# A change to a kernel

A Trainium2 kernel in raw Bass. Each change is traced through the code before it is run; then its result is given, and at the end why.

## The inputs

From the reference program:

~~~python
kernel_name = 'mk_hybrid_d1_jaxref_r8_d1f7bb'
~~~

The reference program's inputs, by name, type and shape:

~~~text
L0_attn_a_x: float32 [32, 256, 128]
L0_attn_a_Wq: float32 [128, 128]
L0_attn_a_bq: float32 [128]
L0_attn_a_Wk: float32 [128, 128]
L0_attn_a_bk: float32 [128]
L0_attn_a_Wv: float32 [64, 128]
L0_attn_a_bv: float32 [64]
L0_attn_a_Wqv: float32 [512, 128]
L0_attn_a_bqv: float32 [512]
L0_attn_a_Ws: float32 [1, 40]
L0_attn_a_bs: float32 [1]
L0_attn_a_Wf: float32 [128, 128]
L0_attn_a_bf: float32 [128]
L0_attn_a_Wr1: float32 [256, 128]
L0_attn_a_br1: float32 [256]
L0_attn_a_Wr2: float32 [128, 256]
L0_attn_a_br2: float32 [128]
L0_attn_a_g1: float32 [128]
L0_attn_a_b1: float32 [128]
L0_attn_a_g2: float32 [128]
L0_attn_a_b2: float32 [128]
L0_attn_b_W_q: float32 [128, 128]
L0_attn_b_W_k: float32 [128, 128]
L0_attn_b_W_v: float32 [128, 128]
L0_attn_b_W_o: float32 [128, 128]
L0_attn_b_beta_param: float32 [16]
L0_ffn_W1: float32 [8, 512, 128]
L0_ffn_b1: float32 [8, 512]
L0_ffn_W2: float32 [8, 128, 512]
L0_ffn_b2: float32 [8, 128]
~~~

## The kernel

This version passes the check below. Parts that the changes do not touch are left out, as marked.

~~~python
import concourse.bass as bass
import concourse.mybir as mybir
from contextlib import ExitStack
F32 = mybir.dt.float32
BF16 = mybir.dt.bfloat16
ALU = mybir.AluOpType
ACT = mybir.ActivationFunctionType
AX = mybir.AxisListType
P = 128
NB, T = 32, 256
NT = T // P
H, HD, R, QK = 16, 8, 8, 32
RD = R * HD
NPART = 3
SROWS = NPART * NPART * HD
MROW = 96
KROWS = MROW + NPART
# ... lines 18 to 23 left out
def active(j, u, lag, total=NB):
    return not isinstance(j, int) or 0 <= 2 * j + u - lag < total
def pair(j, u, lag):
    return j + (u - lag) // 2, (u - lag) % 2
# ... lines 28 to 36 left out
def apart(eng, spare):
    eng.sem_inc(spare, 1)
# ... lines 39 to 41 left out
    def sem(name):
        return ctx.enter_context(nc.semaphore(f"{prefix}_{name}"))
    return sb, sem
def attention_a(nc, d):
    ctx = ExitStack()
    with ctx:
        def sb(name, shape, dt=F32):
            return ctx.enter_context(nc.sbuf_tensor(name, shape, dt))
        def sem(name):
            return ctx.enter_context(nc.semaphore(name))
# ... lines 52 to 83 left out
        parts = [sb(f"a_parts{i}", [P, 2, NPART, T], BF16) for i in range(2)]
        q_st = [sb(f"a_q_st{i}", [P, H, T], BF16) for i in range(2)]
# ... lines 86 to 89 left out
        mpart = sb("a_mpart", [P, NT, 2, NPART, H // 2], BF16)
        mt = [sb(f"a_mt{i}", [NPART * H // 2, T], BF16) for i in range(2)]
# ... lines 92 to 107 left out
        mt_ps = qk_ps[0:NPART * H // 2, 0:T // 2].bitcast(BF16)
        spare = sem("a_spare")
# ... lines 110 to 114 left out
        ffn_b_in = sem("a_ffn_b_in")
        ffn_in = [sem(f"a_ffn_in{i}") for i in range(2)]
        ffn_p = sem("a_ffn_p")
        ffn_d = sem("a_ffn_d")
        ffn_out = sem("a_ffn_out")
        blank = sem("a_blank")
        fold_p = sem("a_fold_p")
        folded = sem("a_folded")
        x_in = sem("a_x_in")
        stats_d = sem("a_stats_d")
        mv_d = sem("a_mv_d")
        norm_d = sem("a_norm_d")
        y_d = sem("a_y_d")
        z_d = sem("a_z_d")
        z_t = sem("a_z_t")
        xn_d = sem("a_xn_d")
        qk_p = sem("a_qk_p")
# ... lines 132 to 138 stand in the diff
        maxed = sem("a_maxed")
# ... lines 140 to 146 stand in the diff
        pv = sem("a_pv")
        ov_d = sem("a_ov_d")
        post = sem("a_post")
        cexp_d = sem("a_cexp_d")
        prod_d = sem("a_prod_d")
        ao_d = sem("a_ao_d")
# ... lines 153 to 162 stand in the diff
        N_LOAD, N_LOAD_V = 4, 8
        FOLD_AT = range(1, 1 + NG // 2)
        block = ctx.enter_context(nc.Block())
        @block.sync
        def _(sp):
            def load_weights():
                for dst, src in ((ident[:, :], d["ident"]), (cols[:, :], d["a_cols"]),
                                 (w_q[:, :], d["a_Wq"]), (w_k[:, :], d["a_Wk"])):
                    sp.dma_start(dst, src).then_inc(loaded, 16)
                for dst, src in ((w_v[:, 0:RD], d["a_Wv_t"]), (b_v[:, 0:RD], d["a_bv_b"]),
                                 (w_qv[:, :, :], d["a_Wqv"].rearrange("(c p) f -> p c f", p=P)),
                                 (w_vn[:, :], d["a_Wv"]),
                                 (s_qv[:, :, :], d["a_sel_qv"].rearrange("(c p) f -> p c f", p=P)),
                                 (s_v[:, :], d["a_sel_v"]),
                                 (b_qv[:, :, :], d["a_bqv_b"].rearrange("(c p) f -> p c f", p=P)),
                                 (b_vr[:, :], d["a_bv_r"])):
                    sp.dma_start(dst, src).then_inc(loaded_v, 16)
# ... lines 180 to 189 left out
                sp.wait_ge(ffn_d, q + 1)
                if q:
                    sp.wait_ge(ffn_out, q * 32)
                for c in range(2):
                    sp.dma_start(d["folded"].rearrange("(q g c) p f -> q c p g f", g=2, c=2)[q, c],
                                 ffn[q % 2][:, :, :]).then_inc(ffn_out, 16)
            def body(j, u):
                n = 2 * j + u
                i = u
                if active(j, u, -1):
                    if not isinstance(j, int) or n >= 1:
                        sp.wait_ge(z_d, n * NT)
                        apart(sp, spare)
                    if not isinstance(j, int) or n >= 0:
                        sp.wait_ge(x_in, (n + 1) * 16)
                        apart(sp, spare)
                    at = pair(j, u, -1)
# ... lines 207 to 222 stand in the diff
                    sp.wait_ge(y_out, n * 16)
                    apart(sp, spare)
                    at = pair(j, u, 0)
# ... lines 226 to 233 stand in the diff
                    sp.dma_start(parts_dram[i].rearrange("c p t -> p c t"),
                                 parts[i][:, :, :, :].rearrange("p q c t -> p (q c) t")).then_inc(parts_out, 16)
                if active(j, u, 0):
                    sp.wait_ge(parts_out, (n + 1) * 16)
                    apart(sp, spare)
                    if isinstance(j, int) and n < 2:
                        sp.wait_ge(zeros_d, 2 * (n + 1))
                    for half_ in range(2):
                        hs = slice(half_ * H // 2, (half_ + 1) * H // 2)
                        if not isinstance(j, int) or n >= 2:
                            sp.wait_ge(shifted, (n - 2) * H + (half_ + 1) * H // 2)
                            apart(sp, spare)
# ... lines 246 to 258 stand in the diff
                    apart(sp, spare)
                    sp.wait_ge(ao_out, (n - 3) * 16)
                    apart(sp, spare)
                    sp.dma_start(ao_dram[at[0], at[1]], ao[1 - i][:, :, :]).then_inc(ao_out, 16)
                if isinstance(j, int) and n in FOLD_AT:
                    store_ffn(n - 1)
            pipeline(sp, body, ahead=1)
            sp.wait_ge(y_out, NB * 16)
            sp.wait_ge(ao_out, NB * 16)
            sp.wait_ge(ffn_out, NG * 16)
        @block.gpsimd
        def _(pool):
            pool.memset(half[:, :], -0.5).then_inc(half_d, 1)
            pool.wait_ge(half_d, 1)
            def body(j, u):
                n = 2 * j + u
                i = u
                if active(j, u, 3):
# ... lines 277 to 280 left out
                    pool.tensor_tensor(
                        prod[:, :, :].rearrange("p g (r e) -> p g r e", r=R),
                        ov[o][:, :, 0:RD].rearrange("p g (r e) -> p g r e", r=R),
                        wgt[:, :, :].unsqueeze(3).broadcast_to([P, H * NT, R, HD]), ALU.mult).then_inc(prod_d, 1)
# ... lines 285 to 314 left out
                if isinstance(j, int) and 0 <= n < 2:
                    pool.memset(k_st[i][MROW:P, :, :], 1.0).then_inc(ones_d, 1)
# ... lines 317 to 319 left out
        def _(act):
            act.wait_ge(loaded, N_LOAD * 16)
            act.mul(b_qs[:, :], cols[:, 0:1], HD ** -0.5).then_inc(folded, 1)
# ... lines 323 to 331 left out
            def body(j, u):
                n = 2 * j + u
                i = u
                for s in range(H):
# ... lines 336 to 339 left out
                    if s == 4 and active(j, u, 0):
                        act.wait_ge(qk_p, n + 1)
                        act.activation(qk[i][:, 0, :], qk_ps[:, 0:T], ACT.Identity, scale=HD ** -0.5,
                                       bias=b_qs[:, 0:1]).then_inc(qk_d, 1)
                        act.activation(qk[i][:, 1, :], qk_ps[:, T:2 * T], ACT.Identity,
                                       bias=cols[:, 1:2]).then_inc(qk_d, 1)
                    if s == 0 and isinstance(j, int) and n in FOLD_AT:
                        act.wait_ge(ffn_p, n)
                        if n > 2:
                            act.wait_ge(ffn_out, (n - 2) * 32)
                        act.copy(ffn[(n - 1) % 2][:, :, :].rearrange("p g f -> p (g f)"), zv_ps[:, :]
                                 ).then_inc(ffn_d, 1)
                    if s == 9 and isinstance(j, int) and n == 0:
                        values_weights()
                    for half_ in range(2):
                        if s == MT_AT[half_] and active(j, u, 1):
# ... lines 356 to 363 stand in the diff
                        act.wait_ge(shifted, b * H + h + 1)
                        if h >= 4 or not isinstance(j, int) or b >= 1:
                            act.wait_ge(pv, b * H + h - 3)
                        act.activation(prob[h % 4][:, :, :].rearrange("p a b -> p (a b)"), t_ps[h % 2][:, :],
                                       ACT.Exp).then_inc(exped, 1)
                    lag, g = (lag, h // 2 - 1) if h >= 2 else (lag + 1, H // 2 - 1)
                    b = n - lag
                    if h % 2 == 0 and active(j, u, lag):
                        act.wait_ge(pv, b * H + 2 * g + 2)
                        if g == 0 and (not isinstance(j, int) or b >= 2):
                            act.wait_ge(prod_d, b - 1)
                        act.copy(ov[(i + lag) % 2][:, 4 * g:4 * g + 4, :],
                                 o_ps[g % 2][:, 0:4 * VC].rearrange("p (g c) -> p g c", g=4)[:, :, 0:CQ]
                                 ).then_inc(ov_d, 1)
                    if s == 15 and active(j, u, 2):
                        act.wait_ge(post, (n - 2) * POST + 5)
# ... lines 380 to 384 left out
        def _(pe):
# ... lines 386 to 398 left out
            def fold(q):
# ... lines 400 to 402 left out
                pe.wait_ge(ffn_in[q % 2], (q // 2 + 1) * 32)
                for g in range(2):
                    at = 2 * g * P
                    for c in range(NI):
                        pe.matmul(zv_ps[:, at:at + P], w1[q % 2][:, g, c, :], w2[q % 2][:, g, c, :],
                                  start=c == 0, stop=c == NI - 1)
                    at += P
                    for c in range(NI):
                        pe.matmul(zv_ps[:, at:at + P], b1[:, 2 * q + g, c:c + 1].broadcast_to([P, P]),
                                  w2[q % 2][:, g, c, :], start=c == 0, stop=False)
                    mm = pe.matmul(zv_ps[:, at:at + P], one_row[:, :], b2[:, 2 * q + g, :], start=False, stop=True)
                mm.then_inc(ffn_p, 1)
            def body(j, u):
                n = 2 * j + u
                i = u
                def score_unit(s, t):
# ... lines 419 to 425 stand in the diff
                        for hh in range(2):
                            mm = pe.matmul(s_ps[t][:, hh * T:(hh + 1) * T],
                                           q_st[o][0:MROW, 2 * g + hh, t * P:(t + 1) * P],
                                           k_st[o][0:MROW, 2 * g + hh, :], start=True, stop=True)
                        mm.then_inc(score, 1)
                for s in range(H):
                    if s == 0 and isinstance(j, int) and n in FOLD_AT:
                        pe.wait_ge(v_d, n)
                        fold(n - 1)
                    if s == 9 and isinstance(j, int) and n == 0:
                        values_weights()
                    if s == 1 and active(j, u, 0):
                        if isinstance(j, int) and n in FOLD_AT:
                            pe.wait_ge(ffn_d, n)
                        pe.wait_ge(z_d, (n + 1) * NT)
                        if not isinstance(j, int) or n >= 1:
# ... lines 442 to 445 left out
                    if s == 3 and active(j, u, 0):
                        pe.wait_ge(xn_d, n + 1)
                        if not isinstance(j, int) or n >= 2:
                            pe.wait_ge(mt_d, 2 * (n - 1))
# ... lines 450 to 456 left out
                    score_unit(s, 0)
                    for half_ in range(2):
                        if s == MT_AT[half_] and active(j, u, 1):
                            b = n - 1
                            pe.wait_ge(mp_d, b * MP + 4 * (half_ + 1))
                            pe.wait_ge(qk_d, min(n + 1, NB) * 2 if isinstance(j, int) else (n + 1) * 2)
                            if half_ or not isinstance(j, int) or b >= 1:
                                pe.wait_ge(mt_d, 2 * b + half_)
                            for t in range(NT):
                                mm = pe.transpose(mt_ps[:, t * P:(t + 1) * P],
                                                  mpart[:, t, half_, :, :].rearrange("p a h -> p (a h)"),
                                                  ident16[:, :])
                            mm.then_inc(mt_p, 1)
                    lag, h = (1, s - OFF) if s >= OFF else (2, s + H - OFF)
                    if active(j, u, lag):
                        b, o = n - lag, (i + lag) % 2
# ... lines 473 to 479 stand in the diff
                            mm = pe.matmul(t_ps[h % 2][:, c * T:(c + 1) * T],
                                           k_st[o][0:KROWS, h, c * P:(c + 1) * P], q_st[o][0:KROWS, h, :],
                                           start=True, stop=True)
                        mm.then_inc(shifted, 1)
                    score_unit(s, 1)
                    lag, h = (lag, h - 1) if h else (lag + 1, H - 1)
                    if active(j, u, lag):
                        b, o = n - lag, (i + lag) % 2
                        g = h // 2
                        pe.wait_ge(exped, b * H + h + 1)
                        if h == 0:
                            pe.wait_ge(v_d, b + 1)
                        if h % 2 == 0 and (g >= 2 or not isinstance(j, int) or b >= 1):
                            pe.wait_ge(ov_d, b * (H // 2) + g - 1)
                        for t in range(NT):
                            for c in range(NT):
# ... lines 496 to 501 left out
        def _(dve):
            def stack_zeros(i):
                dve.memset(k_st[i][64:MROW, :, :], 0.0).then_inc(zeros_d, 1)
                dve.memset(q_st[i][64:MROW, :, :], 0.0).then_inc(zeros_d, 1)
# ... lines 506 to 511 left out
            def body(j, u):
# ... lines 513 to 524 left out
                def split_max(half_, k):
                    b = n - 1
                    hs = slice(half_ * H // 2, (half_ + 1) * H // 2)
                    high, mid, low = (mpart[:, :, half_, c, :] for c in range(NPART))
                    if k:
                        dve.wait_ge(mp_d, b * MP + 4 * half_ + k)
                    else:
                        dve.wait_ge(maxed, b * H + 8 * (half_ + 1))
                        if later(2):
                            dve.wait_ge(mt_p, 2 * (b - 1) + half_ + 1)
                    step = (lambda: dve.tensor_copy(high, nmax[:, :, hs]),
                            lambda: dve.tensor_tensor(nrest[:, :, hs], nmax[:, :, hs], high, ALU.subtract),
                            lambda: dve.tensor_copy(mid, nrest[:, :, hs]),
                            lambda: dve.tensor_tensor(low, nrest[:, :, hs], mid, ALU.subtract))[k]
# ... lines 539 to 562 left out
                def weigh(k, b, o):
                    def wide(a):
                        return a[:, :].unsqueeze(2).broadcast_to([P, H * NT, R])
# ... lines 566 to 574 left out
                    step = (
                        lambda: dve.reciprocal(inv[:, :], ov[o][:, :, CS]),
                        lambda: dve.tensor_tensor(comp[:, :, :], ov[o][:, :, CC:CS], wide(inv), ALU.mult),
                        lambda: dve.tensor_tensor(
                            by_head(comp2), by_head(comp), vp[o][:, :, CQ:CQ + H].rearrange("p i h -> p h i")
                            .unsqueeze(3).broadcast_to([P, H, NT, R]), ALU.add),
# ... lines 581 to 620 left out
                if active(j, u, 0):
# ... lines 622 to 627 left out
                    dve.tensor_tensor(vp[i][:, :, :], zv_ps[:, 0:NT * VC].rearrange("p (i c) -> p i c", i=NT),
                                      b_v[:, :].unsqueeze(1).broadcast_to([P, NT, VC]), ALU.add).then_inc(v_d, 1)
# ... lines 630 to 632 left out
def dense(nc, d):
    ctx = ExitStack()
    with ctx:
        sb, sem = memory(nc, ctx, "b")
# ... lines 637 to 649 left out
        yb, z, on = two("yb", [P, C, P]), two("z", [P, C, P]), two("on", [P, C * P])
# ... lines 651 to 656 left out
        spare = sem("spare")
# ... lines 658 to 681 left out
        later = lambda j, n, k: not isinstance(j, int) or n >= k
# ... lines 683 to 685 left out
        def _(sp):
# ... lines 687 to 694 left out
            def body(j, u):
                n, i = 2 * j + u, u
                if has(j, u, -1):
                    at = pair(j, u, -1)
# ... lines 699 to 715 left out
                if has(j, u, 1):
                    at = pair(j, u, 1)
# ... lines 718 to 726 left out
                if has(j, u, 3):
                    sp.wait_ge(x2_d, n - 2)
                    apart(sp, spare)
                    at = pair(j, u, 3)
# ... lines 731 to 736 left out
        def _(pool):
# ... lines 738 to 746 left out
            rows = lambda a: a[:, :].unsqueeze(1).broadcast_to([P, C, P])
            def body(j, u):
# ... lines 749 to 754 left out
                if has(j, u, 2):
# ... lines 756 to 762 left out
                    pool.tensor_tensor(xb[i][:, :, :], x1[i][:, :, :],
                                       wc[i][:, 1, :].unsqueeze(1).broadcast_to([P, C, P]), ALU.add
# ... lines 765 to 919 left out
def attention_b(nc, d):
    ctx = ExitStack()
    with ctx:
        sb, sem = memory(nc, ctx, "c")
        SEG = 64
        NS = T // SEG
        HV = H * HD
        MW = HV + H
        VP = 2 * 2 * (HD + 1)
        WIN = 96
        VW = VP * (H // 2 - 1) + WIN
        ST = 8
# ... lines 932 to 951 left out
        parts = two("parts", [P, 2, NPART, T], BF16)
        q_st, k_st = two("q_st", [P, H, T], BF16), two("k_st", [P, H, T], BF16)
# ... lines 954 to 963 left out
        mpart = sb("mpart", [P, NT, 2, NPART, H // 2], BF16)
        mt = [sb(f"mt{i}", [NPART * H // 2, T], BF16) for i in range(2)]
# ... lines 966 to 968 left out
        xt, x3, xb, x4 = (two(a, [P, NT, P]) for a in ("xt", "x3_", "xb", "x4_"))
        z4, z4t = sb("z4", [P, NT, P]), sb("z4t", [P, T])
        bank = [ctx.enter_context(nc.psum_tensor(f"c_bank{i}", [P, 512], F32)) for i in range(6)]
        ps_a, ps_b, ps_c, s_ps = *bank[0:3], bank[3:5]
        t_ps = bank[5][:, 0:T]
        o_ps = ctx.enter_context(nc.psum_tensor("c_o_bank", [P, NT, 512], F32))
        mt_ps = ps_a[0:NPART * H // 2, 0:T // 2].bitcast(BF16)
        spare, loaded, loaded_late = sem("spare"), sem("loaded"), sem("loaded_late")
        const_d, beta_d = sem("const_d"), sem("beta_d")
        mask_d = sem("mask_d")
        zeros_d, ones_d = sem("zeros_d"), sem("ones_d")
        x_in, xt_in, wc_in = sem("x_in"), sem("xt_in"), sem("wc_in")
        stat_d = [sem(f"stat_d{i}") for i in range(2)]
        mv_d = [sem(f"mv_d{i}") for i in range(2)]
        norm_d = [sem(f"norm_d{i}") for i in range(2)]
        z_d, zt_p, zt_d = sem("z_d"), sem("zt_p"), sem("zt_d")
# ... lines 985 to 991 stand in the diff
        sk_p, sk_d = sem("sk_p"), sem("sk_d")
        mem_p = sem("mem_p")
        mz_d = sem("mz_d")
        read_p = sem("read_p")
        read_d = sem("read_d")
# ... lines 997 to 1003 stand in the diff
        at_p, at_d = sem("at_p"), sem("at_d")
        wo_p, x3_d, xb_d = sem("wo_p"), sem("x3_d"), sem("xb_d")
        z4_d, z4_p, z4t_d, g_p, x4_d, x4_out = (sem(a) for a in ("z4_d", "z4_p", "z4t_d", "g_p", "x4_d", "x4_out"))
        USES_A = [(at_d, 2, 3), (kq_d, 2, 0), (mt_d, 2, 1)]
        USES_B = [(zt_d, 1, 0), (x3_d, 1, 3), (vs_d, 2, 0), (z4t_d, 1, 3), (x4_d, 1, 3)]
        def free(eng, uses, k, j, u):
            n = 2 * j + u
            if not isinstance(j, int):
                s, per, lag = uses[k - 1]
                eng.wait_ge(s, (n - lag - (k == 0) + 1) * per)
                return
            for m, (s, per, lag) in enumerate(uses):
                done = min(n - lag - (m >= k) + 1, NB)
                if done > 0:
                    eng.wait_ge(s, done * per)
# ... lines 1019 to 1027 stand in the diff
                                                                        e=HD + 1)[:, :, :, p]
        def turn(s):
            return (1, s - OFF) if s >= OFF else (2, s + ST - OFF)
        def before(lag, g):
            return (lag, g - 1) if g else (lag + 1, ST - 1)
        block = ctx.enter_context(nc.Block())
        @block.sync
        def _(sp):
            def load_weights():
                for dst, src in ((ident[:, :], d["ident"]),
                                 (w_kq[:, :, :].rearrange("p a f -> p (a f)"), d["b_Wkq_t"]),
                                 (w_v[:, :], d["b_Wv_t"])):
                    sp.dma_start(dst, src).then_inc(loaded, 16)
                for dst, src in ((causal32[:, :], d["causal"]), (diag[:, :], d["diag"]), (w_o[:, :], d["b_Wo_t"]),
                                 (beta[:, 0:1], d["b_beta"])):
# ... lines 1043 to 1054 stand in the diff
                        sp.wait_ge(x_in, (n + 2) * 16)
                        apart(sp, spare)
                    if later(j, n, 0):
                        sp.wait_ge(z_d, (n + 1) * NT)
                        apart(sp, spare)
                    sp.dma_start(x[i][:, :, :], x_dram[at[0], at[1]]).then_inc(x_in, 16)
                if isinstance(j, int) and n == -2:
                    load_weights()
                if active(j, u, 2):
                    at = pair(j, u, 2)
                    sp.wait_ge(xt_in, (n - 2) * 16)
                    apart(sp, spare)
                    sp.wait_ge(wc_in, (n - 2) * 16)
                    apart(sp, spare)
                    if later(j, n, 4):
                        sp.wait_ge(x3_d, n - 3)
                        apart(sp, spare)
                        sp.wait_ge(g_p, n - 3)
                        apart(sp, spare)
                        sp.wait_ge(xb_d, n - 3)
                        apart(sp, spare)
                    sp.dma_start(xt[i][:, :, :], x_dram[at[0], at[1]]).then_inc(xt_in, 16)
                    sp.dma_start(wc[i][:, :, :].rearrange("p a f -> p (a f)"), wc_dram[at[0]]).then_inc(wc_in, 16)
                def stack(h2):
                    hs = slice(h2 * H // 2, (h2 + 1) * H // 2)
                    if later(j, n, 2):
                        sp.wait_ge(shifted, (n - 2) * ST + (h2 + 1) * ST // 2)
                        apart(sp, spare)
                    for a in range(NPART):
# ... lines 1084 to 1094 stand in the diff
                    sp.dma_start(parts_dram[i].rearrange("c p t -> p c t"),
                                 parts[i][:, :, :, :].rearrange("p q c t -> p (q c) t")).then_inc(parts_out, 16)
                    sp.wait_ge(parts_out, (n + 1) * 16)
                    apart(sp, spare)
# ... lines 1099 to 1108 stand in the diff
                    sp.wait_ge(x4_d, n - 2)
                    apart(sp, spare)
                    sp.wait_ge(x4_out, (n - 3) * 16)
                    apart(sp, spare)
                    sp.dma_start(out_dram[at[0], at[1]], x4[1 - i][:, :, :]).then_inc(x4_out, 16)
            pipeline(sp, body, ahead=2)
            sp.wait_ge(x4_out, NB * 16)
        @block.gpsimd
        def _(pool):
            def const(k, ins):
                ins.then_inc(const_d, 1)
                pool.wait_ge(const_d, k)
            def value_consts(i):
                const(3 + 7 * i, pool.memset(uv[i][:, :, :], 0.0))
                const(4 + 7 * i, pool.memset(uv[i][0:SEG, :, HV:MW], 1.0))
                const(5 + 7 * i, pool.memset(vb[i][:, :, :], 0.0))
                for t in range(NT):
                    for h2 in range(2):
                        const(6 + 7 * i + 2 * t + h2, pool.memset(value_part(vb[i], t, h2)[:, :, :, HD:], 1.0))
            const(1, pool.memset(half[:, :], -0.5))
            const(2, pool.memset(skn[:, :, :], 0.0))
            def stack_ones(i):
                pool.memset(k_st[i][MROW:P, :, :], 1.0).then_inc(ones_d, 1)
# ... lines 1132 to 1138 left out
            def body(j, u):
                n, i = 2 * j + u, u
                if active(j, u, 1):
                    b, o = n - 1, 1 - i
                    pool.wait_ge(vs_d, 2 * (b + 1))
                    if later(j, b, 2):
                        pool.wait_ge(pv, (b - 1) * ST)
                    apart(pool, spare)
                    for k in range(VD):
                        t, h2 = k // 2, k % 2
                        pool.tensor_scalar(value_part(vb[o], t, h2)[:, :, :, 0:HD],
                                           vs[h2 * SEG:(h2 + 1) * SEG, 2 * t:2 * t + 2, :].rearrange(
                                               "k s (g a e) -> k s g a e", a=2, e=HD)[:, :, :, h2],
# ... lines 1152 to 1181 left out
                if active(j, u, 3):
# ... lines 1183 to 1186 left out
                    pool.tensor_tensor(xb[1 - i][:, :, :], x3[1 - i][:, :, :],
                                       wc[1 - i][:, 1, :].unsqueeze(1).broadcast_to([P, NT, P]), ALU.add
# ... lines 1189 to 1201 left out
        def _(act):
            act.wait_ge(loaded, N_LOAD * 16)
            act.copy(ident16[:, :], ident[:, :]).then_inc(mask_d, 1)
            def masks():
                act.wait_ge(loaded_late, N_LATE * 16)
                act.copy(causal[:, :].rearrange("p (c f) -> p c f", c=4),
                         causal32[:, 0:P].unsqueeze(1).broadcast_to([P, 4, P])).then_inc(mask_d, 1)
                act.copy(causal_t[:, :].rearrange("p (c f) -> p c f", c=NS),
                         causal32[:, P:].unsqueeze(1).broadcast_to([P, NS, SEG])).then_inc(mask_d, 1)
                act.activation(bexp[:, :], beta[:, 0:1], ACT.Exp, scale=-1.0).then_inc(beta_d, 1)
            def body(j, u):
                n, i = 2 * j + u, u
                for s in range(ST):
                    lag, g = turn(s)
                    if active(j, u, lag):
                        b = n - lag
                        act.wait_ge(shifted, b * ST + g + 1)
                        if g >= 4 or later(j, b, 1):
                            act.wait_ge(pv, b * ST + g - 3)
# ... lines 1221 to 1236 left out
                    if s == 0 and active(j, u, 0):
                        act.wait_ge(zt_p, n + 1)
                        act.copy(zt[i][:, :, :, :], ps_b[:, 0:T].rearrange("p (s t) -> p s t", s=NS).unsqueeze(2)
                                 .broadcast_to([P, NS, 2, SEG])).then_inc(zt_d, 1)
                    if s == 1 and active(j, u, 0):
                        act.wait_ge(kq_p, n + 1)
                        act.copy(kq[i][:, 0, :], ps_a[:, 0:T]).then_inc(kq_d, 1)
                        act.mul(kq[i][:, 1, :], ps_a[:, T:2 * T], HD ** -0.5).then_inc(kq_d, 1)
                    if s == 3 and active(j, u, 0):
                        act.wait_ge(vs_p, n + 1)
                        if later(j, n, 2):
                            act.wait_ge(mem_p, (n - 1) * 3)
                        else:
                            act.wait_ge(const_d, 9 + 7 * n)
                        act.copy(uv[i][0:SEG, :, 0:HV], ps_b[0:SEG, 0:(NS - 1) * P].rearrange("p (s f) -> p s f", f=P)
                                 ).then_inc(vs_d, 1)
                        if later(j, n, 1):
                            act.wait_ge(v_d, n * VD)
                        act.copy(vs[:, :, :].rearrange("p s f -> p (s f)"), ps_b[:, :]).then_inc(vs_d, 1)
                        act.wait_ge(pn_d, (n + 1) * 2)
                        if later(j, n, 1):
                            act.wait_ge(sg_d, n)
                        act.activation(nexp[:, :, :], neg[:, :, :], ACT.Exp).then_inc(nexp_d, 1)
                    for h2 in range(2):
                        if s == MT_AT[h2] and active(j, u, 1):
# ... lines 1262 to 1273 stand in the diff
                        act.copy(z4t[:, :], ps_b[:, 0:T]).then_inc(z4t_d, 1)
                if isinstance(j, int) and n == 0:
                    masks()
            pipeline(act, body, ahead=1)
        @block.tensor
        def _(pe):
            pe.wait_ge(loaded, N_LOAD * 16)
            def body(j, u):
                n, i = 2 * j + u, u
                o = 1 - i
                for s in range(ST):
                    lag, g = turn(s)
                    if active(j, u, lag):
                        b, st = n - lag, (i + lag) % 2
# ... lines 1288 to 1294 stand in the diff
                        for c in range(NS):
                            cs = slice(c * SEG, (c + 1) * SEG)
                            for hh in range(2):
                                mm = pe.matmul(t_ps[hh * SEG:(hh + 1) * SEG, cs],
                                               k_st[st][0:KROWS, 2 * g + hh, cs], q_st[st][0:KROWS, 2 * g + hh, cs],
                                               start=False, stop=True, skip_group_check=True)
                        mm.then_inc(shifted, 1)
                    if s in S_AT and active(j, u, 1):
                        b = n - 1
                        q = S_AT.index(s)
# ... lines 1305 to 1311 stand in the diff
                            if w >= 2 or later(j, b, 1):
                                pe.wait_ge(maxed, b * ST + w - 1)
                            pe.matmul(s_ps[t][:, :], ident16[:, :], causal[:, :], start=True, stop=True)
                            for c in range(4):
                                h = 4 * q + c
                                mm = pe.matmul(s_ps[t][:, c * P:(c + 1) * P], q_st[o][0:MROW, h, ts],
                                               k_st[o][0:MROW, h, ts], start=False, stop=True,
                                               skip_group_check=True)
                            mm.then_inc(score, 1)
                    if s == 0 and active(j, u, 1):
                        b = n - 1
                        pe.wait_ge(sg_d, b + 1)
                        if later(j, b, 1):
                            pe.wait_ge(read_d, b * 9)
                        apart(pe, spare)
                        for c in range(NS - 1):
# ... lines 1328 to 1336 left out
                    if active(j, u, lag):
                        b, st = n - lag, (i + lag) % 2
                        pe.wait_ge(exped, b * ST + g + 1)
# ... lines 1340 to 1403 left out
                    for h2 in range(2):
                        if s == MT_AT[h2] and active(j, u, 1):
                            b = n - 1
                            pe.wait_ge(mp_d, b * MP + 4 * (h2 + 1))
                            if h2:
                                pe.wait_ge(mt_d, 2 * b + 1)
# ... lines 1410 to 1415 left out
                            mm.then_inc(mt_p, 1)
# ... lines 1417 to 1427 left out
        def _(dve):
            def stack_zeros(i):
                dve.memset(k_st[i][64:MROW, :, :], 0.0).then_inc(zeros_d, 1)
                dve.memset(q_st[i][64:MROW, :, :], 0.0).then_inc(zeros_d, 1)
# ... lines 1432 to 1452 left out
            def body(j, u):
                n, i = 2 * j + u, u
                o = 1 - i
                def split_max(h2, k):
                    b = n - 1
                    hs = slice(h2 * H // 2, (h2 + 1) * H // 2)
                    high, mid, low = (mpart[:, :, h2, c, :] for c in range(NPART))
                    if k:
                        dve.wait_ge(mp_d, b * MP + 4 * h2 + k)
                    else:
                        dve.wait_ge(maxed, b * ST + 4 * (h2 + 1))
                        if later(j, b, 1):
                            dve.wait_ge(mt_p, 2 * (b - 1) + h2 + 1)
                    step = (lambda: dve.tensor_copy(high, nmax[:, :, hs]),
                            lambda: dve.tensor_tensor(nrest[:, :, hs], nmax[:, :, hs], high, ALU.subtract),
                            lambda: dve.tensor_copy(mid, nrest[:, :, hs]),
                            lambda: dve.tensor_tensor(low, nrest[:, :, hs], mid, ALU.subtract))[k]
                    step().then_inc(mp_d, 1)
                def reduce_unit(q, t):
                    b = n - 1
                    w = 2 * q + t
                    dve.wait_ge(score, b * ST + w + 1)
# ... lines 1475 to 1491 left out
                def read(c, k):
# ... lines 1493 to 1504 left out
                    elif k == 2:
                        dve.tensor_tensor(by_head(am[o][:, c, :]), by_head(ps_c[:, 0:HV]),
                                          dr[:, c, :].unsqueeze(2).broadcast_to([P, H, HD]), ALU.mult
# ... lines 1508 to 1513 left out
                for s in range(ST):
# ... lines 1515 to 1576 left out
                    if s == 7 and active(j, u, 2):
                        b = n - 2
                        dve.wait_ge(pv, (b + 1) * ST)
                        if later(j, b, 1):
                            dve.wait_ge(at_p, b)
                        out = [o_ps[h2 * SEG:(h2 + 1) * SEG, :, 0:VP * H // 2].rearrange(
                            "q t (g s a e) -> q t g s a e", s=2, a=2, e=HD + 1)[:, :, :, h2] for h2 in range(2)]
                        by_pair = lambda a, h2: a[h2 * SEG:(h2 + 1) * SEG, :, :].rearrange(
                            "q t (g a) -> q t g a", a=2)
                        for h2 in range(2):
                            dve.reciprocal(by_pair(dinv, h2), out[h2][:, :, :, :, HD]).then_inc(ad_d, 1)
                        dve.wait_ge(ad_d, AD * b + 2)
                        for h2 in range(2):
                            for t in range(NT):
                                dve.tensor_tensor(
                                    ad[h2 * SEG:(h2 + 1) * SEG, t, :].rearrange("q (g a e) -> q g a e", a=2, e=HD),
                                    out[h2][:, t, :, :, 0:HD],
                                    by_pair(dinv, h2)[:, t].unsqueeze(3).broadcast_to([SEG, H // 2, 2, HD]),
# ... lines 1595 to 1603 left out
def laid_out(I):
# ... lines 1605 to 1608 left out
    on_rows = lambda v: np.broadcast_to(v, (P, v.shape[0]))
    dh = np.arange(P).reshape(H, HD).T.ravel()
    ws = a("Ws")[0]
    sel_qv = np.zeros((H, QK, H), np.float32)
    sel_v = np.zeros((R, HD, R), np.float32)
# ... lines 1614 to 1620 left out
    diag = np.concatenate([(t % H)[:, None] == (t // HD)[None], (t % H)[:, None] == np.arange(H)[None]], 1)
    out = {
        "x": a("x"),
        "a_Wq": a("Wq")[dh].T, "a_Wk": a("Wk")[dh].T, "a_Wv_t": a("Wv").T, "a_Wv": a("Wv"), "a_Wqv": a("Wqv"),
        "a_bv_b": on_rows(a("bv")), "a_bv_r": np.broadcast_to(a("bv")[:, None], (RD, P)),
        "a_bqv_b": np.broadcast_to(a("bqv")[:, None], (QK * H, P)),
        "a_sel_qv": sel_qv.reshape(QK * H, H), "a_sel_v": sel_v.reshape(RD, R),
        "a_cols": np.stack([a("bq")[dh], a("bk")[dh], a("g1"), a("b1"), np.broadcast_to(a("bs"), P)], 1),
# ... lines 1629 to 1634 left out
        "b_Wv_t": b("W_v").T, "b_Wo_t": b("W_o").T, "b_beta": np.repeat(b("beta_param"), HD)[:, None],
# ... lines 1636 to 1640 left out
SCRATCH = {
    "a_parts_dram": ((2, 2 * NPART, P, T), BF16), "a_m_dram": ((2, 2, NPART * H // 2, T), BF16),
    "c_parts_dram": ((2, 2 * NPART, P, T), BF16), "c_m_dram": ((2, 2, NPART * H // 2, T), BF16),
# ... lines 1644 to 1660 left out
~~~

## The check

Each version is built for the chip and then run in the instruction-level simulator with its race detector on. The run must end, and the outputs must be finite and agree with the reference within bounds. A version can fail by a data race, a semaphore race, a deadlock, NaN or inf, wrong values, a read of memory that it has not written, or a refusal by the build. The simulator fills memory that was never written with NaN and refuses most reads of bytes that still belong to an earlier tile.

## Change 1, to the kernel above

~~~diff
--- before.py
+++ after.py
@@ -132,7 +132,7 @@
         qk_d = sem("a_qk_d")
         split_d = sem("a_split_d")
         parts_out = sem("a_parts_out")
-        stack_in = [sem(f"a_stack_in{i}") for i in range(2)]
+        stack_in = [[sem(f"a_stack_in{i}{k}") for k in range(2)] for i in range(2)]
         v_p = sem("a_v_p")
         v_d = sem("a_v_d")
         score = sem("a_score")
@@ -140,7 +140,6 @@
         mp_d = sem("a_mp_d")
         mt_p = sem("a_mt_p")
         mt_d = sem("a_mt_d")
-        mt_out = sem("a_mt_out")
         m_in = [sem(f"a_m_in{i}") for i in range(2)]
         shifted = sem("a_shifted")
         exped = sem("a_exped")
@@ -153,10 +152,10 @@
         y_out = sem("a_y_out")
         ao_out = sem("a_ao_out")
         parts_dram = d["a_parts_dram"]
-        m_dram = d["a_m_dram"]
         pairs = lambda a: a.rearrange("(j u) (i p) f -> j u p i f", u=2, p=P)
         x_dram, y_dram, ao_dram = pairs(d["x"]), pairs(d["y"]), pairs(d["ao"])
         SPLIT, NORM, MP, POST = 4, 7, 8, 9
+        MI = NPART * 16
         OFF = 11
         S_AT = (1, 2, 3, 4, 6, 7, 8, 9)
         MT_AT = (6, 11)
@@ -207,16 +206,6 @@
                     sp.dma_start(x[1 - i][:, :, :], x_dram[at[0], at[1]]).then_inc(x_in, 16)
                 if isinstance(j, int) and n == -1:
                     load_weights()
-                def shift_rows(half_):
-                    b, o = n - 1, 1 - i
-                    sp.wait_ge(mt_d, 2 * b + half_ + 1)
-                    apart(sp, spare)
-                    sp.dma_start(m_dram[o, half_], mt[half_][:, :]).then_inc(mt_out, 16)
-                    sp.wait_ge(mt_out, (2 * b + half_ + 1) * 16)
-                    apart(sp, spare)
-                    hs = slice(half_ * H // 2, (half_ + 1) * H // 2)
-                    sp.dma_start(q_st[o][MROW:KROWS, hs, :],
-                                 m_dram[o, half_].rearrange("(a h) t -> a h t", a=NPART)).then_inc(m_in[half_], 16)
                 if active(j, u, 0):
                     sp.wait_ge(y_d, (n + 1) * NT)
                     apart(sp, spare)
@@ -226,8 +215,6 @@
                     sp.dma_start(y_dram[at[0], at[1]], y[i][:, :, :]).then_inc(y_out, 16)
                 if isinstance(j, int) and n + 1 in FOLD_AT:
                     load_ffn(n)
-                if active(j, u, 1):
-                    shift_rows(0)
                 if active(j, u, 0):
                     sp.wait_ge(split_d, (n + 1) * SPLIT)
                     apart(sp, spare)
@@ -246,13 +233,11 @@
                         for a in range(NPART):
                             sp.dma_start(q_st[i][a * NPART * HD:(a + 1) * NPART * HD, hs, :],
                                          parts_dram[i, a].rearrange("(d h) t -> d h t", d=HD)[:, hs].unsqueeze(0)
-                                         .broadcast_to([NPART, HD, H // 2, T])).then_inc(stack_in[half_], 16)
+                                         .broadcast_to([NPART, HD, H // 2, T])).then_inc(stack_in[i][half_], 16)
                         sp.dma_start(k_st[i][0:SROWS, hs, :],
                                      parts_dram[i, NPART:2 * NPART].rearrange("c (d h) t -> (c d) h t", d=HD)[:, hs]
                                      .unsqueeze(0).broadcast_to([NPART, NPART * HD, H // 2, T])
-                                     ).then_inc(stack_in[half_], 16)
-                if active(j, u, 1):
-                    shift_rows(1)
+                                     ).then_inc(stack_in[i][half_], 16)
                 if active(j, u, 3):
                     at = pair(j, u, 3)
                     sp.wait_ge(ao_d, (n - 2) * NT)
@@ -356,8 +341,14 @@
                             b = n - 1
                             act.wait_ge(mt_p, 2 * b + half_ + 1)
                             if not isinstance(j, int) or b >= 1:
-                                act.wait_ge(mt_out, (2 * b + half_ - 1) * 16)
+                                act.wait_ge(m_in[half_], b * MI)
                             act.copy(mt[half_][:, :], mt_ps).then_inc(mt_d, 1)
+                            act.wait_ge(mt_d, 2 * b + half_ + 1)
+                            hs = slice(half_ * H // 2, (half_ + 1) * H // 2)
+                            for a in range(NPART):
+                                act.dma_start(q_st[1 - i][MROW + a:MROW + a + 1, hs, :],
+                                              mt[half_][a * H // 2:(a + 1) * H // 2, :]
+                                              ).then_inc(m_in[half_], 16)
                     lag, h = (1, s - OFF) if s >= OFF else (2, s + H - OFF)
                     b = n - lag
                     if active(j, u, lag):
@@ -419,7 +410,7 @@
                     if s in S_AT and active(j, u, 1):
                         b, o, g = n - 1, 1 - i, S_AT.index(s)
                         if g % (H // 4) == 0 and t == 0:
-                            pe.wait_ge(stack_in[g // (H // 4)], (b + 1) * 4 * 16)
+                            pe.wait_ge(stack_in[o][g // (H // 4)], (pair(j, u, 1)[0] + 1) * 4 * 16)
                         w = 2 * g + t
                         if w >= 2 or not isinstance(j, int) or b >= 1:
                             pe.wait_ge(maxed, b * H + w - 1)
@@ -473,7 +464,7 @@
                         if isinstance(b, int) and b < 2 and h == 0:
                             pe.wait_ge(ones_d, b + 1)
                         if h % (H // 2) == 0:
-                            pe.wait_ge(m_in[h // (H // 2)], (b + 1) * 16)
+                            pe.wait_ge(m_in[h // (H // 2)], (b + 1) * MI)
                         if h >= 2 or not isinstance(j, int) or b >= 1:
                             pe.wait_ge(exped, b * H + h - 1)
                         for c in range(NT):
@@ -985,7 +976,7 @@
         kq_p, kq_d = sem("kq_p"), sem("kq_d")
         pn_d, nexp_d, sg_d = sem("pn_d"), sem("nexp_d"), sem("sg_d")
         split_d, parts_out = sem("split_d"), sem("parts_out")
-        stack_in = [sem(f"stack_in{i}") for i in range(2)]
+        stack_in = [[sem(f"stack_in{i}{k}") for k in range(2)] for i in range(2)]
         vs_p = sem("vs_p")
         vs_d = sem("vs_d")
         v_d = sem("v_d")
@@ -997,7 +988,7 @@
         u_d = sem("u_d")
         score, maxed = sem("score"), sem("maxed")
         mp_d = sem("mp_d")
-        mt_p, mt_d, mt_out = sem("mt_p"), sem("mt_d"), sem("mt_out")
+        mt_p, mt_d = sem("mt_p"), sem("mt_d")
         m_in = [sem(f"m_in{i}") for i in range(2)]
         shifted, exped, pv = sem("shifted"), sem("exped"), sem("pv")
         ad_d = sem("ad_d")
@@ -1019,9 +1010,10 @@
         later = lambda j, b, k: not isinstance(j, int) or b >= k
         pairs = lambda a: a.rearrange("(j u) (i p) f -> j u p i f", u=2, p=P)
         x_dram, out_dram, wc_dram = pairs(d["x2"]), pairs(d["out"]), d["folded"]
-        parts_dram, m_dram = d["c_parts_dram"], d["c_m_dram"]
+        parts_dram = d["c_parts_dram"]
         flat = lambda a: a[:, :, :].rearrange("p c f -> p (c f)")
         N_LOAD, N_LATE, SPLIT, MP, AD, VD = 3, 4, 4, 8, 6, 4
+        MI = NPART * 16
         MT_AT = (3, 7)
         def value_part(a, t, p):
             return a[p * SEG:(p + 1) * SEG, t, 0:VP * H // 2].rearrange("k (g s a e) -> k s g a e", s=2, a=2,
@@ -1043,12 +1035,6 @@
                     sp.dma_start(dst, src).then_inc(loaded_late, 16)
             def body(j, u):
                 n, i = 2 * j + u, u
-                def shift_rows(h2):
-                    b, o = n - 1, 1 - i
-                    sp.wait_ge(mt_out, (2 * b + h2 + 1) * 16)
-                    apart(sp, spare)
-                    sp.dma_start(q_st[o][MROW:KROWS, h2 * H // 2:(h2 + 1) * H // 2, :],
-                                 m_dram[o, h2].rearrange("(a h) t -> a h t", a=NPART)).then_inc(m_in[h2], 16)
                 if active(j, u, -2):
                     at = pair(j, u, -2)
                     if later(j, n, -1):
@@ -1084,11 +1070,11 @@
                         sp.dma_start(q_st[i][a * NPART * HD:(a + 1) * NPART * HD, hs, :],
                                      parts_dram[i, NPART + a].rearrange("(d h) t -> d h t", d=HD)[:, hs]
                                      .unsqueeze(0).broadcast_to([NPART, HD, H // 2, T])
-                                     ).then_inc(stack_in[h2], 16)
+                                     ).then_inc(stack_in[i][h2], 16)
                     sp.dma_start(k_st[i][0:SROWS, hs, :],
                                  parts_dram[i, 0:NPART].rearrange("c (d h) t -> (c d) h t", d=HD)[:, hs]
                                  .unsqueeze(0).broadcast_to([NPART, NPART * HD, H // 2, T])
-                                 ).then_inc(stack_in[h2], 16)
+                                 ).then_inc(stack_in[i][h2], 16)
                 if active(j, u, 0):
                     sp.wait_ge(split_d, (n + 1) * SPLIT)
                     apart(sp, spare)
@@ -1099,10 +1085,6 @@
                     if isinstance(j, int) and n < 2:
                         sp.wait_ge(zeros_d, 2 * (n + 1))
                     stack(0)
-                if active(j, u, 1):
-                    shift_rows(0)
-                    shift_rows(1)
-                if active(j, u, 0):
                     stack(1)
                 if active(j, u, 3):
                     at = pair(j, u, 3)
@@ -1262,12 +1244,13 @@
                             b = n - 1
                             act.wait_ge(mt_p, 2 * b + h2 + 1)
                             if later(j, b, 1):
-                                act.wait_ge(mt_out, (2 * b + h2 - 1) * 16)
+                                act.wait_ge(m_in[h2], b * MI)
                             act.copy(mt[h2][:, :], mt_ps).then_inc(mt_d, 1)
                             act.wait_ge(mt_d, 2 * b + h2 + 1)
-                            if h2 or later(j, b, 1):
-                                act.wait_ge(mt_out, (2 * b + h2) * 16)
-                            act.dma_start(m_dram[1 - i, h2], mt[h2][:, :]).then_inc(mt_out, 16)
+                            for a in range(NPART):
+                                act.dma_start(q_st[1 - i][MROW + a:MROW + a + 1, h2 * H // 2:(h2 + 1) * H // 2, :],
+                                              mt[h2][a * H // 2:(a + 1) * H // 2, :]
+                                              ).then_inc(m_in[h2], 16)
                     if s == 5 and active(j, u, 3):
                         b = n - 3
                         act.wait_ge(z4_p, b + 1)
@@ -1288,7 +1271,7 @@
                         if isinstance(b, int) and b < 2 and g == 0:
                             pe.wait_ge(ones_d, b + 1)
                         if g % (ST // 2) == 0:
-                            pe.wait_ge(m_in[g // (ST // 2)], (b + 1) * 16)
+                            pe.wait_ge(m_in[g // (ST // 2)], (b + 1) * MI)
                         if g >= 1 or later(j, b, 1):
                             pe.wait_ge(exped, b * ST + g)
                         pe.matmul(t_ps, ident16[:, :], causal_t[:, :], start=True, stop=True)
@@ -1305,7 +1288,7 @@
                         if isinstance(b, int) and b == 0 and q == 0:
                             pe.wait_ge(mask_d, 3)
                         if q % 2 == 0:
-                            pe.wait_ge(stack_in[q // 2], (b + 1) * 4 * 16)
+                            pe.wait_ge(stack_in[o][q // 2], (pair(j, u, 1)[0] + 1) * 4 * 16)
                         for t in range(NT):
                             w = 2 * q + t
                             ts = slice(t * P, (t + 1) * P)
~~~

### Trace

1. Hunks in order.
- `attention_a`: `stack_in` becomes a 2x2 list, slot by half.
- `mt_out` and `m_dram` are dropped; `MI = NPART * 16` = 48 is added.
- SP: `shift_rows` and its two calls go; stack DMAs increment `stack_in[i][half_]`.
- ACT: the wait before the `mt` copy becomes `m_in[half_] >= b * MI`, followed by a wait on `mt_d` and three DMAs from `mt[half_]` rows to `q_st[1 - i]` partitions 96, 97 and 98.
- PE: new `stack_in[o][...]` and `m_in` thresholds.
- `attention_b`: the same set. The old ACT DMA to `m_dram` is replaced, and `stack(0)` and `stack(1)` become adjacent.

2. Semaphore names. `stack_in` is used on SP at `stack_in[i][half_]` and on PE at `stack_in[o][...]`, both updated in both phases. Every printed use of `mt_out` and `m_dram` is removed. Each phase gains two semaphores and loses one, a net of one. The scratch entries `a_m_dram` and `c_m_dram` remain declared but unread, which removes no data.

3. Per-slot thresholds. `pair(j, u, 1)[0]` is `j + (u - 1) // 2`. For u=0 the block is b = 2j-1, o = 1, index j-1, so the wait is j*64. For u=1, b = 2j, o = 0, index j, wait (j+1)*64. Block 0 waits slot 0 for 64; block 1 waits slot 1 for 64; block 2 waits slot 0 for 128; block 31 (j=16, u=0) waits slot 1 for 16*64 = 1024. Each half of a block gets 3 q DMAs and 1 k DMA, 4*16 = 64. The counts agree. In `attention_b`, `o = 1 - i` is bound at the top of the PE body.

4. Can DMAs of two blocks on one `stack_in` semaphore be in flight together? The Trainium skill's DMA page warns that shared semaphores let a later DMA's early increments fill an earlier count. In `attention_a`, block n+2 uses the slot of block n, and SP first waits `shifted, (n - 2) * H + (half_ + 1) * H // 2`, which for block n+2 means n*16+8 or n*16+16. PE emits `shifted` for block n from s=11 on, while `S_AT` ends at 9, so both `stack_in` waits for block n precede those increments. Ordered. In `attention_b` the positions `S_AT` and `OFF` are left out, but the shift of half h2 needs `m_in[h2]`, hence `mt[h2]`, hence `mp_d`, hence `maxed` over that half, hence its scores, which follow the `stack_in` wait. SP waits `(h2 + 1) * ST // 2` per half. This closes without the positions.

5. `m_in` counts. Each block and half issues three DMAs of 16, total 48 = MI. Block 0 half 0: ACT issues without a wait, and PE waits 48. Block 1: ACT waits 48 before copying to `mt[0]`, then issues toward 96. Block 31: ACT waits 31*48 = 1488, PE waits 1536. At a wait for (b+1)*48, no increment of block b+1 can have started before all of block b landed, because ACT itself waits (b+1)*48 first. Only the complete sum satisfies each wait. The two halves have separate semaphores.

6. Source buffer. `act.copy(mt[half_][:, :], mt_ps).then_inc(mt_d, 1)` is followed by `act.wait_ge(mt_d, 2 * b + half_ + 1)`. ACT is the only incrementer: block 0 gives 1 then 2, block 1 gives 3 then 4. The wait means the copy has completed before the first DMA, and the other two follow in ACT program order. Overwrite by the next block is held by the `m_in` wait of step 5. Source reads are done when those increments arrive.

7. Operand form. `a * H // 2` is 0, 8, 16, so source rows are [0:8], [8:16], [16:24] of a 24-row tensor, shape [8, 256] bf16. The destination is [1, 8, 256], the same 2048 elements in h, t order; apart from the unit dim the shapes are equal. The kept stack DMA already pairs [24, 8, 256] with [3, 8, 8, 256]. Partition steps on both sides come only from dim 0, so the skill's warning about later dims stepping partitions does not apply. Types match, so no cast is asked of the ACT queue. PE transposes order the rows `"p a h -> p (a h)"`, a major, so row a*8+h goes to partition 96+a, head h, as the old `"(a h) t -> a h t"` did.

8. Destination overwrite. Did SP's removed place in program order protect `q_st[o]` rows 96:99 from readers of block b-2 = n-3? ACT must now know those reads ended. In `attention_a` at s=6 of trip n, ACT has already run exp units of block n-2 up to h = 5+5 = 10, with `act.wait_ge(shifted, b * H + h + 1)`; that exceeds every count of block n-3. In `attention_b` units of lag 2 end in the trip before, so block n-3 is also past. Concurrent score matmuls read only `q_st[o][0:MROW]`, partitions 0 to 95, and the stacks of the current block go to the other slot. Closed.

9. First read. PE shift of block 0 reads `0:KROWS`, 99 rows: 0 to 71 stacked, 72 to 95 zeroed under `zeros_d`, 96 to 98 from ACT, awaited at h=0 and h=8 through `m_in[0]` and `m_in[1]`. Each half covers its eight heads. `k_st` ones still wait on `ones_d`.

10. What else leaned on the removed SP wait for `mt_d`? `parts_dram[i]` is rewritten for block n after `split_d`, and block n-2's stack reads must be over. ACT copied `mt` half 1 of block n-2 in trip n-1, after `mt_p`, which needs all its scores and both `stack_in` waits. Only then does ACT produce `qk_d` (trip n, s=4) or `kq_d` (s=1). The GpSimd split is left out, but it consumes `qk` and so must follow those. The chain reaches `split_d` and SP.

11. FFN loads: `load_ffn`'s waits are left out. SP still executes `store_ffn(n - 2)` before `load_ffn(n)`, and its `ffn_d` wait follows the fold that used that slot's `ffn_in`. Other SP transfers carry their own waits (`x_in`, `y_out`, `parts_out`, `ao_out`, `xt_in`).

12. Deadlock. ACT gains only waits on its own copy and its own older DMAs. PE's `m_in[0]` at s=11 depends on ACT at s=6; `m_in[1]` at h=8 (next trip, s=3) on ACT at s=11. SP loses waits. In `attention_b`, `stack(1)` in trip n waits for block n-2 shifts, needing nothing SP issues later. No cycle. PE awaits the last block's `m_in`, so no new DMA is left pending.

13. The riskiest new access is the ACT DMA into `q_st[1 - i]` rows 96 to 98, no longer behind SP's stack order. ACT's earlier exp waits on `shifted` close it, and the split `stack_in` covers the lost pacing. The residual doubt is the builder's handling of the SBUF to SBUF shape. The forecast is that the version passes.

Verdict before the run: it passes the check (chance of passing: 88 in 100).

### Result

The version passed the check. It also gave the right result on a Trainium2 chip.

## Why change 1 passed

A near version failed with a semaphore race:

~~~text
SemaphoreRace: SP (I-113) increments semaphore 128:a_stack_in1 from 64 to 80 and is not ordered after PE (I-2090)'s wait for it >= 64, which can be met by SP (I-87) (incremented it to 16), SP (I-88) (incremented it to 32), SP (I-89) (incremented it to 48), SP (I-90) (incremented it to 64) and also by SP (I-88) (incremented it to 32), SP (I-89) (incremented it to 48), SP (I-90) (incremented it to 64) and this update: on hardware the wait may pass after either.
~~~

From that version to this one (the hunks that bear on the fault; 3 others are left out):

~~~diff
--- before.py
+++ after.py
@@ -133,5 +133,5 @@
         split_d = sem("a_split_d")
         parts_out = sem("a_parts_out")
-        stack_in = [sem(f"a_stack_in{i}") for i in range(2)]
+        stack_in = [[sem(f"a_stack_in{i}{k}") for k in range(2)] for i in range(2)]
         v_p = sem("a_v_p")
         v_d = sem("a_v_d")
@@ -234,9 +234,9 @@
                             sp.dma_start(q_st[i][a * NPART * HD:(a + 1) * NPART * HD, hs, :],
                                          parts_dram[i, a].rearrange("(d h) t -> d h t", d=HD)[:, hs].unsqueeze(0)
-                                         .broadcast_to([NPART, HD, H // 2, T])).then_inc(stack_in[half_], 16)
+                                         .broadcast_to([NPART, HD, H // 2, T])).then_inc(stack_in[i][half_], 16)
                         sp.dma_start(k_st[i][0:SROWS, hs, :],
                                      parts_dram[i, NPART:2 * NPART].rearrange("c (d h) t -> (c d) h t", d=HD)[:, hs]
                                      .unsqueeze(0).broadcast_to([NPART, NPART * HD, H // 2, T])
-                                     ).then_inc(stack_in[half_], 16)
+                                     ).then_inc(stack_in[i][half_], 16)
                 if active(j, u, 3):
                     at = pair(j, u, 3)
@@ -411,5 +411,5 @@
                         b, o, g = n - 1, 1 - i, S_AT.index(s)
                         if g % (H // 4) == 0 and t == 0:
-                            pe.wait_ge(stack_in[g // (H // 4)], (b + 1) * 4 * 16)
+                            pe.wait_ge(stack_in[o][g // (H // 4)], (pair(j, u, 1)[0] + 1) * 4 * 16)
                         w = 2 * g + t
                         if w >= 2 or not isinstance(j, int) or b >= 1:
~~~

The easiest place to break was the count on a stack semaphore once `shift_rows` no longer paced SP. Before the change, SP's `sp.wait_ge(mt_d, 2 * b + half_ + 1)` stood ahead of the next block's stack DMAs. PE waits for `stack_in[1]` at s=6 (g=4), just before the half 0 transpose at `MT_AT[0]`, also 6, so `mt_d` reaching 1 proved that both stack waits of block 0 had passed.

Without that wait and with one semaphore per half, the near version failed. I-87 to I-90 raise `a_stack_in1` to 64; I-113, likely block 1's first half 1 stack DMA, takes it to 80. PE's wait for 64 could be met by I-88, I-89, I-90 and I-113 while I-87 is still outstanding. The message states the ordering rule, and the Trainium skill's DMA page gives the same hazard for DMAs in flight on one semaphore.

`.then_inc(stack_in[i][half_], 16)` puts block 1 on another semaphore. The next user of the slot is block 2, held by `sp.wait_ge(shifted, (n - 2) * H + (half_ + 1) * H // 2)`, thus 8 and 16; PE emits those shifts from s=11, after both stack waits of block 0. PE's `(pair(j, u, 1)[0] + 1) * 4 * 16` counts one slot's blocks: 64 for blocks 0 and 1, 128 for block 2.

The trace in hindsight. The forecast was right. Steps 3 and 4 decided it: the per-slot counts, and the `shifted` wait that orders block n+2's increments after PE's stack waits for block n. Step 4 did not ask what had ordered the single semaphore earlier, though step 13 credits the split with "the lost pacing". Step 10 rested on the left-out GpSimd split, and step 11 on left-out `load_ffn` lines; step 4 worked around unseen positions in the second phase. The build and simulator pass settles step 13's doubt about the builder accepting the SBUF to SBUF shape; the reported chip run gave the right result with it.

To carry over. When a change removes a wait from a queue that issues DMAs, check which later increments on a shared semaphore that wait was holding back, and whether a partial earlier group plus a later DMA can now reach the threshold.
